# A change to a kernel

A Trainium2 kernel in raw Bass. Each change is traced through the code before it is run; then its result is given, and at the end why.

## The inputs

The reference program's inputs, by name, type and shape:

~~~text
x: float32 [8, 56, 128]
ctx_1024: float32 [8, 1500, 128]
mask_1x1xSxS2_ik1: int32 [1, 1, 56, 1500]
L0_xattn_Wq: float32 [128, 128]
L0_xattn_bq: float32 [128]
L0_xattn_Wk: float32 [128, 128]
L0_xattn_bk: float32 [128]
L0_xattn_Wv: float32 [128, 128]
L0_xattn_bv: float32 [128]
L0_xattn_Wo: float32 [128, 128]
L0_xattn_bo: float32 [128]
L0_ffn_wf: float32 [128, 128]
L0_ffn_uf: float32 [128, 128]
L0_ffn_bf: float32 [128]
L0_ffn_wi: float32 [128, 128]
L0_ffn_ui: float32 [128, 128]
L0_ffn_bi: float32 [128]
L0_ffn_wc: float32 [128, 128]
L0_ffn_uc: float32 [128, 128]
L0_ffn_bc: float32 [128]
L0_ffn_wo: float32 [128, 128]
L0_ffn_uo: float32 [128, 128]
L0_ffn_bo: float32 [128]
L0_ffn_in_c: float32 [128]
L1_xattn_w_q: float32 [128, 128]
L1_xattn_w_k: float32 [128, 128]
L1_xattn_w_v: float32 [128, 128]
L1_xattn_w_o: float32 [128, 128]
L1_xattn_b_o: float32 [128]
L1_ffn_Wg: float32 [128, 8]
L1_ffn_bg: float32 [8]
L1_ffn_W1: float32 [8, 128, 512]
L1_ffn_b1: float32 [8, 512]
L1_ffn_W2: float32 [8, 512, 128]
L1_ffn_b2: float32 [8, 128]
L2_xattn_Wq: float32 [128, 128]
L2_xattn_Wk: float32 [128, 128]
L2_ffn_task_ids: int32 [4]
L2_ffn_gw1: float32 [128, 256]
L2_ffn_gb1: float32 [256]
L2_ffn_gw2: float32 [256, 8]
L2_ffn_gb2: float32 [8]
L2_ffn_We1: float32 [8, 128, 256]
L2_ffn_be1: float32 [8, 256]
L2_ffn_We2: float32 [8, 256, 128]
L2_ffn_be2: float32 [8, 128]
L2_ffn_Ws1: float32 [128, 256]
L2_ffn_bs1: float32 [256]
L2_ffn_Ws2: float32 [256, 128]
L2_ffn_bs2: float32 [128]
L3_xattn_ln1_w: float32 [128]
L3_xattn_ln1_b: float32 [128]
L3_xattn_ln2_w: float32 [128]
L3_xattn_ln2_b: float32 [128]
L3_xattn_Wq: float32 [128, 1024]
L3_xattn_Wkv: float32 [128, 2048]
L3_xattn_Wo: float32 [1024, 128]
L3_ffn_W: float32 [128, 128]
L3_ffn_b: float32 [128]
L3_ffn_lora_down: float32 [4, 100]
L3_ffn_lora_up: float32 [50, 4]
L3_ffn_down_aux: float32 [100, 128]
L3_ffn_up_aux: float32 [128, 50]
~~~

## The kernel

This version passes the check below. Parts that the changes do not touch are left out, as marked.

~~~python
from contextlib import ExitStack
import concourse.bass as bass
from concourse import mybir
F32 = mybir.dt.float32
BF16 = mybir.dt.bfloat16
I32 = mybir.dt.int32
U32 = mybir.dt.uint32
ALU = mybir.AluOpType
ACT = mybir.ActivationFunctionType
X_AX = mybir.AxisListType.X
XY_AX = mybir.AxisListType.XY
NB, NQ, D = 8, 56, 128
T = NB * NQ
NK = 1500
CH, CK = 12, 125
NH, DH = 16, 8
PAIRS = NH // 2
# ... lines 18 to 21 left out
NEXP = 8
FF1, FF2 = 512, 256
TOPK = 32
NEG = -1.0e9
LOWEST = -3.0e38
SCALES = [1.0, 8.0 ** -0.5, 8.0 ** -0.5, 0.125]
PRIME = 1
UNIT = 8 * NQ
PAIR = 2 * NQ
VW = 1 + 2 * DH
BELOW = -3.0e38
WEIGHED = 4
PV_PRIME = 2
TR_PRIME = 4
TURNS = 3 * PAIRS
# ... lines 37 to 42 left out
UNITS = 2 * NB
# ... lines 44 to 53 left out
        self.base, self.k = base, 0
# ... lines 55 to 58 left out
MARKS = {0: 56, 1: 52, 3: 56}
class Ring:
    def __init__(self, base, skip):
        self.base, self.skip, self.k = base, skip % 4, 0
# ... lines 63 to 65 left out
def groups(chunks):
    return [list(range(g, min(g + GRP, chunks))) for g in range(0, chunks, GRP)]
# ... lines 68 to 71 left out
def megakernel(nc, A, scratch, out):
    ctx = ExitStack()
    with ctx:
        def sb(name, shape, dt=F32):
            return ctx.enter_context(nc.sbuf_tensor(name, shape, dt))
        sems = {}
        def S(name):
            if name not in sems:
                sems[name] = ctx.enter_context(nc.semaphore(name))
            return sems[name]
        X = sb("X", [NQ, NB, D])
        XN = sb("XN", [NQ, NB, D])
        XNT = sb("XNT", [D, T])
        ident = sb("ident", [128, 128])
        hmask = sb("hmask", [128, NH])
        pmask = sb("pmask", [128, 2])
# ... lines 88 to 108 left out
        YT = SUB[:, 0, :]
# ... lines 110 to 134 left out
        NAT = sb("NAT", [CK, CH, D])
        CT = sb("CT", [D, NK])
        KTT = sb("KTT", [D, 2, NK3])
        KT = KTT[:, 0, :]
        VV = sb("VV", [128, 2, (CH + 1) * PAIRS * VW])
        V = VV[:, 0, 0:(CH + 1) * D].rearrange("p (c d) -> p c d", d=D)
        VP = VV[:, :, 0:CH * PAIRS * VW].rearrange("p b (c j w) -> p b c j w", c=CH, j=PAIRS)
# ... lines 142 to 146 left out
        SU = ST[:, :, :].rearrange("p u (c n) -> p u c n", n=UNIT)
        flat = ST[:, :, :].rearrange("p u n -> p (u n)")
        RAW = flat[:, 0:11 * D].rearrange("p (n d) -> p n d", d=D)
        P = flat[:, 0:2 * NK].rearrange("p (r n) -> p r n", r=2)
        E = flat[:, 2 * NK:3 * NK]
        SC = flat[:, 3 * NK:5 * NK].rearrange("p (r n) -> p r n", r=2)
        PT = flat[:, 5 * NK:5 * NK + 2 * CH * 128].rearrange("p (r c n) -> p r c n", r=2, c=CH)
        XN2 = flat[0:NQ, 0:NB * D].rearrange("p (b d) -> p b d", d=D)
        MI = flat[0:NQ, 11 * D:11 * D + NK].bitcast(I32)
        MM = sb("MM", [128, NK], BF16)
# ... lines 157 to 160 left out
        SUMS = SUB[0:CK, 0:2, :]
# ... lines 162 to 164 left out
        rdu = sb("rdu", [PAIR, 4])
        rdv = sb("rdv", [PAIR, 4, 2])
        ZU = sb("ZU", [PAIR, PAIRS, 2, DH])
        ZS = sb("ZS", [128, 2, 128])
        Z = ZS[:, 0, :]
        ZT = ZS[:, 1, :]
        cstat = sb("cstat", [CK, CH, 6])
# ... lines 172 to 183 stand in the diff
        W3T = flat[:, 4096:7168]
        G3 = flat[:, 7168:9216].rearrange("p (h d) -> p h d", h=NH)
        wo3 = sb("wo3", [128, PAIRS, D])
        LT = sb("LT", [D, T])
        LN_ = sb("LN_", [NQ, NB, D])
        H = VV[:, 0, 0:3 * T].rearrange("p (r t) -> p r t", r=3)
        HG = KTT[:, 0, 0:3 * T].rearrange("p (r t) -> p r t", r=3)
        GH = E[:, 0:2 * T].rearrange("p (r t) -> p r t", r=2)
# ... lines 192 to 202 left out
        OU = LT[0:VW, :]
# ... lines 204 to 206 left out
        PS = ctx.enter_context(nc.psum_tensor("PS", [128, 4, 512], F32))
        TR = ctx.enter_context(nc.psum_tensor("TR", [128, 2, 512], F32))
        PO = ctx.enter_context(nc.psum_tensor("PO", [128, 512], F32))
        PM = ctx.enter_context(nc.psum_tensor("PM", [128, 512], F32))
# ... lines 211 to 214 left out
        WK = [wk[0][:, :], wk[1][:, :], tw["L2_xattn_Wk"]]
# ... lines 216 to 219 left out
        def stand(eng, sem, value):
            eng.wait_ge(sem, value)
            eng.sem_inc(S("turns"), 1)
# ... lines 223 to 225 left out
        def _(sp):
            sp.dma_start(X[:, :, :], A["x"].rearrange("b q d -> q b d")).then_inc(S("x_in"), 16)
            sp.dma_start(MI[:, :], A["mask_1x1xSxS2_ik1"][0, 0, :, :]).then_inc(S("mask_in"), 16)
            for layer in range(4):
                with sp.Fori(0, NB) as b:
                    if layer in (0, 2, 3):
# ... lines 232 to 236 left out
                        if layer:
                            sp.wait_ge(S(f"nat_used{[0, 0, 0, 2][layer]}"), NB + PRIME)
                        sp.dma_start(NAT[:, :, :], A["ctx_1024"][bass.ds(b, 1), :, :].rearrange(
                            "a (p c) d -> p (a c) d", c=CH)).then_inc(S(f"nat_in{layer}"), 16)
                    if layer in (1, 2):
                        sp.wait_ge(S("ct_saved"), 16 * NB + 16)
                        sp.wait_ge(S("ct_used0"), NB)
                        if layer == 2:
                            sp.wait_ge(S("ct_used1"), NB + PRIME)
                        stand(sp, S(("", "ct_used1", "k_ps2")[layer]), b + PRIME)
                        sp.dma_start(CT[:, :], scratch[bass.ds(b, 1), :, :].rearrange(
                            "a p n -> p (a n)")).then_inc(S(f"ct_in{layer}"), 16)
                    if layer == 0:
                        stand(sp, S("ct_made"), b + 1)
# ... lines 251 to 254 left out
            sp.wait_ge(S("out_saved"), 16)
            sp.wait_ge(S("ct_saved"), 16 * NB + 16)
        @block.gpsimd
        def _(pool):
            n = [0]
            def link(ins):
                n[0] += 1
# ... lines 262 to 268 stand in the diff
            pool.sem_inc(S("tr_ready2"), TR_PRIME)
            for layer in (0, 1, 3):
                pool.sem_inc(S(f"weighed{layer}"), WEIGHED)
                pool.sem_inc(S(f"out_made{layer}"), PRIME)
            link(pool.memset(ident[:, :], 0.0))
            link(pool.memset(ones[:, :], 1.0))
            link(pool.memset(esel[:, :, :], 0.0))
            link(pool.memset(epst[:, :], EPS))
            link(pool.memset(QB[:, :, :], 0.0))
            link(pool.memset(hmask[:, :], 1.0))
            link(pool.memset(pmask[:, :], 1.0))
            link(pool.affine_select(out=ident[:, :], in_=ident[:, :], compare_op=ALU.not_equal, fill=1.0,
                                    base=0, pattern=[[-1, 128]], channel_multiplier=1))
            link(pool.affine_select(out=esel[:, :, :], in_=esel[:, :, :], compare_op=ALU.not_equal, fill=1.0,
                                    base=0, pattern=[[-1, NEXP], [0, 128]], channel_multiplier=1))
            link(pool.memset(pm[:, :], 1.0))
            link(pool.memset(VV[:, :, :], 1.0))
            link(pool.memset(I8[:, :], 0.0))
            link(pool.memset(MM[:, :], 0.0))
            i8 = I8[:, :].rearrange("p (h q) -> p h q", q=NQ)
            link(pool.affine_select(out=i8, in_=i8, compare_op=ALU.not_equal, fill=1.0,
                                    base=0, pattern=[[0, 8], [-1, NQ]], channel_multiplier=1))
            for m, w, k in ((hmask, DH, NH), (pmask, HQ, 2), (pm, NQ, 2)):
                link(pool.affine_select(out=m[:, :], in_=m[:, :], compare_op=ALU.is_ge, fill=0.0,
                                        base=0, pattern=[[-w, k]], channel_multiplier=1))
                link(pool.affine_select(out=m[:, :], in_=m[:, :], compare_op=ALU.is_ge, fill=0.0,
                                        base=w - 1, pattern=[[w, k]], channel_multiplier=-1))
            link(pool.iota(iota8[:, :], pattern=[[1, NEXP]], base=0, channel_multiplier=0,
                           allow_small_or_imprecise_dtypes=True))
            pool.tensor_tensor(sel[:, :], ident[:, 0:NQ], ident[:, HQ:HQ + NQ], ALU.add).then_inc(S("const"), 1)
            def load(dst, src, name):
                pool.dma_start(dst, src, allow_slow_non_contiguous=True).then_inc(S(name), 16)
            def queries(layer):
                pool.wait_ge(S("q_ready"), layer + 1)
                with pool.Fori(0, NB // 2) as i:
                    for par in range(2):
                        stand(pool, S(f"weighed{layer}"), 2 * (2 * i + par) - 3 + WEIGHED)
                        pool.tensor_tensor(
# ... lines 307 to 310 left out
                            ALU.mult).then_inc(S(f"q_made{layer}"), 1)
# ... lines 312 to 345 left out
            for dst, src in ((ld_, "lora_down"), (lu_, "lora_up"), (da_, "down_aux"), (ua_, "up_aux")):
                load(dst, A[f"L3_ffn_{src}"], "w_lora")
            queries(1)
            pool.wait_ge(S("moe_done"), 1)
            load(w1b[:, 0:8, :], A["L2_ffn_We1"].rearrange("e p f -> p e f"), "w_moe2")
            load(w1b[:, 8, :], A["L2_ffn_Ws1"], "w_moe2")
# ... lines 352 to 358 stand in the diff
                    QB[:, :, 0:NQ],
# ... lines 360 to 373 stand in the diff
            pool.wait_ge(S("w_l3s"), 16 * 5)
            pool.wait_ge(S("xn_ready"), 8)
            link(pool.tensor_tensor(LN_[:, :, :], XN2[:, :, :],
                                    w2B[:, :].rearrange("p (a d) -> p a d", a=1).to_broadcast([NQ, NB, D]), ALU.mult))
            link(pool.tensor_tensor(LN_[:, :, :], LN_[:, :, :],
                                    b2B[:, :].rearrange("p (a d) -> p a d", a=1).to_broadcast([NQ, NB, D]), ALU.add))
            base = n[0]
            pool.wait_ge(S("lat_t"), 1)
            pool.wait_ge(S("q3_ready"), NH)
            with pool.Fori(0, NB // 2) as i:
                for par in range(2):
                    b = 2 * i + par
                    stand(pool, S("weighed3"), 2 * b - 3 + WEIGHED)
                    pool.tensor_copy(KTT[:, par, NK:NK3], LT[:, bass.ds(b * NQ, NQ)]).then_inc(S("v3_ready"), 1)
                    pool.tensor_copy(QP[:, par, :].rearrange("p (h q) -> p h q", q=NQ),
                                     Q3[:, :, bass.ds(b * NQ, NQ)]).then_inc(S("v3_ready"), 1)
                    stand(pool, S("weighed3"), 2 * b - 2 + WEIGHED)
# ... lines 391 to 393 left out
                    pool.tensor_tensor(V3[0:CK, par, 0:CH, :], NAT[:, :, :],
                                       w1B[0:CK, :].rearrange("p (a d) -> p a d", a=1).to_broadcast([CK, CH, D]),
                                       ALU.mult).then_inc(S("pool_step"), 1)
                    pool.wait_ge(S("pool_step"), b + base + 1)
                    pool.tensor_tensor(V3[0:CK, par, 0:CH, :], V3[0:CK, par, 0:CH, :],
                                       b1B[0:CK, :].rearrange("p (a d) -> p a d", a=1).to_broadcast([CK, CH, D]),
                                       ALU.add).then_inc(S("v3_ready"), 1)
        @block.tensor
        def _(pe):
            def ln_pe(k, src):
                pe.wait_ge(S("xn_ready"), k + 1)
                for b in range(NB):
                    mm = pe.transpose(PM[:, b * NQ:(b + 1) * NQ], src[:, b, :], ident[0:NQ, 0:NQ])
                mm.then_inc(S("xnt_ps"), 1)
                pe.wait_ge(S("xnt_ready"), k + 1)
            def unit_pe(layer):
# ... lines 410 to 419 left out
                def prepare(ring, b, what):
                    for kind, g in what:
# ... lines 422 to 428 left out
                        if kind == "ct" or kind == "xt":
                            n = 4 if kind == "ct" else 3
                            for i in range(n):
                                mm = pe.transpose(o[:, i * CK:(i + 1) * CK], NAT[:, n * g + i, :], ident[0:CK, 0:CK])
                        elif kind == "kt":
                            if layer == 0 and g == 0:
                                pe.wait_ge(S("ct_made"), b + 1)
                            mm = pe.matmul(o[:, 0:500], WK[layer], CT[:, g * 500:(g + 1) * 500],
                                           start=True, stop=True)
                        else:
                            n = CH // len(values)
                            for i in range(n):
                                c = n * g + i
                                mm = pe.matmul(o[0:CK, i * D:(i + 1) * D], CT[:, c * CK:(c + 1) * CK],
# ... lines 443 to 461 left out
                def weigh(u, b, up, par, p):
                    o = (PO, PM)[up]
                    if layer == 3 and p == 0:
                        pe.wait_ge(S("v3_ready"), 4 * b + 4 + PRIME)
                    pe.wait_ge(S(f"exp_made{layer}"), 3 * u + p + 1)
                    cs = [4 * p, 4 * p + 1, 4 * p + 2, 4 * p + 3] + ([CH] if p == 2 and chunks > CH else [])
                    if layer == 3:
                        for c in cs:
                            mm = pe.matmul(o[:, 0:UNIT], V3[0:size(c), par, c, :], SU[0:size(c), up, c, :],
                                           start=(c == 0), stop=(c == chunks - 1))
                    else:
                        for i in range(4):
                            for c in cs:
                                mm = pe.matmul(o[0:VW, i * PAIR:(i + 1) * PAIR],
                                               VP[0:CK, par, c, 4 * up + i, :],
                                               SU[0:CK, up, c, i * PAIR:(i + 1) * PAIR],
                                               start=(c == 0 and i == 0), stop=(c == CH - 1 and i == 3),
                                               skip_group_check=True)
                    if p == 2:
                        mm.then_inc(S(f"weighed{layer}"), 1)
                def sums_turn(u, up):
                    if layer == 3:
                        pe.wait_ge(S("sums_made3"), u + 1)
                        mm = pe.matmul(TR[:, 0, 0:UNIT], ones[0:CK, :], SUMS[:, up, :], start=True, stop=True)
                    else:
                        stand(pe, S(f"raw_out{layer}"), u + 1)
                        for i in range(4):
                            mm = pe.transpose(TR[0:PAIR, 0, i * VW:(i + 1) * VW], OU[:, i * PAIR:(i + 1) * PAIR],
                                              ident[0:VW, 0:VW])
                    mm.then_inc(S(f"sums_turned{layer}"), 1)
                def project_turn(b):
                    pe.wait_ge(out_made, 2 * b + 2 + PRIME)
# ... lines 494 to 496 left out
                def project(b):
# ... lines 498 to 504 left out
                    else:
                        for h in range(NH):
                            mm = pe.matmul(y, O3[:, h, :], M3[:, h, :], start=(h == 0), stop=(h == NH - 1))
                        mm.then_inc(S(f"y_ready{layer}"), 1)
                def first_scores_wait(done, b):
                    pe.wait_ge(used, done)
                    if layer == 3:
                        pe.wait_ge(S("v3_ready"), 4 * b + 2 + PRIME)
                    else:
                        pe.wait_ge(S(f"q_made{layer}"), b + 1)
                def slot(ring, i, s):
                    u, b, bn, bp = 4 * i + s, 2 * i + s // 2, 2 * i + (s + 1) // 2, 2 * i + (s - 1) // 2
                    first, last = isinstance(u, int) and u == 0, isinstance(u, int) and u == UNITS - 1
                    drain = isinstance(u, int) and u == UNITS
                    ready = isinstance(u, int) and u < 3
                    def part(p):
                        if not first:
                            weigh(u - 1, bp, (s - 1) % 2, ((s - 1) // 2) % 2, p)
                    def scores(c):
                        if not (last or drain):
                            score(ring, c, ((s + 1) // 2) % 2, (s + 1) % 2)
                    part(0)
                    if not drain:
                        if not first:
                            pe.wait_ge(out_made, u - 1 + PRIME)
                        maxima_turn(u, s % 2)
                        if s % 2 and not last:
                            first_scores_wait(ring.base + ring.k, bn)
                        scores(0)
                        scores(1)
                        maxima_spread(u)
                        scores(2)
                        scores(3)
# ... lines 538 to 547 stand in the diff
                    part(2)
                    scores(8)
                    scores(9)
                    if not first:
                        if not drain and s % 2 and not ready:
                            pe.wait_ge(S(f"tail{layer}"), b + PRIME)
                        if drain:
                            pe.wait_ge(out_made, u - 1 + PRIME)
                        sums_turn(u - 1, (s - 1) % 2)
                    for c in range(10, chunks):
                        scores(c)
                    if prep:
                        prepare(ring, b + 1, late if s % 2 == 0 else values)
                    if drain:
# ... lines 562 to 571 left out
                n0, turn = ring.k, per_turn(layer)
                assert n0 == ahead(layer)
                with pe.Fori(0, NB // 2 - 1) as i:
                    ring = Ring(i * turn + n0, n0)
                    for s in range(2, 6):
                        slot(ring, i, s)
                    assert ring.k == turn
                ring = Ring((NB // 2 - 1) * turn + n0, n0)
                for s in range(2, 5):
                    slot(ring, NB // 2 - 1, s)
                pe.wait_ge(S(f"tail{layer}"), NB + PRIME)
            def top_pe():
                def keys(b):
                    pe.wait_ge(S("ct_in2"), 16 * (b + 1))
                    pe.wait_ge(S("scores_out"), PAIRS * b + PRIME)
                    for n in range(3):
                        mm = pe.matmul(PS[:, n, 0:500], WK[2], CT[:, n * 500:(n + 1) * 500],
                                       start=True, stop=True)
                    mm.then_inc(S("k_ps2"), 1)
                def scores(b, j):
                    if j == 0:
                        pe.wait_ge(S("qb_ready2"), b + 1)
                        pe.wait_ge(S("k_ready2"), b + 1)
                    else:
                        pe.wait_ge(S("scores_out"), PAIRS * b + j + PRIME)
                    for n in range(3):
# ... lines 598 to 645 stand in the diff
            for i in range(len(RAWS)):
                if i >= 4:
                    pe.wait_ge(S("tw_ready"), i - 3)
                pe.transpose(PS[:, i % 4, 0:128], RAW[:, i, :], ident[:, :]).then_inc(S("tw_ps"), 1)
            pe.wait_ge(S("tw_ready"), len(RAWS))
            def project_q(layer):
                pe.matmul(PM[:, 0:T], WQ[layer], XNT[:, :], start=True, stop=True)\
# ... lines 653 to 655 left out
            pe.matmul(PO[0:1, 0:D], colat["bv"], wo[0][:, :], start=True, stop=False)
            pe.matmul(PO[0:1, 0:D], ones[0:1, 0:1], rbo0, start=False, stop=True).then_inc(S("bvo_ps"), 1)
# ... lines 658 to 663 left out
            for t in range(NB):
                pe.wait_ge(S("c_ready"), t + 1)
                for g, n_ in enumerate(("f", "i", "c")):
                    o = PS[:, t % 2, g * NQ:(g + 1) * NQ]
                    pe.matmul(o, tw[f"L0_ffn_w{n_}"], XNT[:, t * NQ:(t + 1) * NQ], start=True, stop=False)
                    mm = pe.matmul(o, tw[f"L0_ffn_u{n_}"], cst[:, t % 2, :], start=False, stop=True)
                mm.then_inc(S("z_gates"), 1)
            pe.wait_ge(S("c_ready"), NB + 1)
            for t in range(NB):
# ... lines 673 to 675 left out
                mm = pe.matmul(o, ones[0:1, 0:NQ], rbos, start=False, stop=True)
            mm.then_inc(S("h_ps"), 1)
# ... lines 678 to 682 left out
            def moe_pe(which):
                blocks = moe_blocks(which)
                w1, w2, b2 = (w1a, w2a, b2a) if which == 0 else (w1b, w2b, b2b)
                if which == 0:
                    pe.wait_ge(S("w_moe1"), 16 * 6)
                    for b in range(NB):
                        o = PO[0:NQ, b * NEXP:(b + 1) * NEXP]
                        pe.matmul(o, XNT[:, b * NQ:(b + 1) * NQ], wg1[:, :], start=True, stop=False)
                        mm = pe.matmul(o, ones[0:1, 0:NQ], grow[:, 0, :], start=False, stop=True)
                else:
                    pe.wait_ge(S("w_moe2"), 16 * 12)
                    for k in range(2):
                        mm = pe.matmul(PS[:, k, 0:T], gw1[:, k * 128:(k + 1) * 128], XNT[:, :],
                                       start=True, stop=True)
                    mm.then_inc(S("gh_ps"), 1)
                    pe.wait_ge(S("gh_ready"), 2)
                    for b in range(NB):
# ... lines 700 to 702 left out
                        mm = pe.matmul(o, ones[0:1, 0:NQ], grow[:, 1, :], start=False, stop=True)
                mm.then_inc(S("lg_ps"), 1)
                pe.wait_ge(S("gate_ready"), which + 1)
                for b in range(NB):
                    mm = pe.transpose(PO[0:NEXP, b * NQ:(b + 1) * NQ], gt[:, b, :], ident[0:NQ, 0:NQ])
                mm.then_inc(S("gt_ps"), 1)
                pe.wait_ge(S("gt_ready"), which + 1)
                done = len(moe_blocks(0)) if which else 0
# ... lines 711 to 797 left out
        def _(act):
# ... lines 799 to 810 left out
            def unit_act(layer):
# ... lines 812 to 819 left out
                def prepare(ring, b, par, what):
# ... lines 821 to 840 left out
                    if what == values and layer < 2:
                        act.wait_ge(used, ring.base + ring.k)
                        act.nop().then_inc(S(f"ct_used{layer}"), 1)
                def copy_out(ring, c, vp):
                    o = bank(ring)
                    act.activation(SU[0:size(c), vp, c, :], o[0:size(c), 0:UNIT], ACT.Copy).then_inc(used, 1)
                def exps(u, up, p):
                    act.wait_ge(S(f"shifted{layer}"), 3 * u + p + 1)
                    w = SU[0:CK, up, 4 * p:4 * p + 4, :]
                    ins = act.activation(w, w, ACT.Exp, scale=SCALES[layer])
                    if p == 2 and chunks > CH:
                        w = SU[0:NQ, up, CH, :]
                        ins = act.activation(w, w, ACT.Exp, scale=SCALES[layer])
                    ins.then_inc(S(f"exp_made{layer}"), 1)
                def slot(ring, i, s):
                    u, b, par = 4 * i + s, 2 * i + s // 2, (s // 2 + 1) % 2
                    last = isinstance(u, int) and u == UNITS - 1
# ... lines 858 to 862 left out
                    def turned(b):
                        act.wait_ge(S(f"zt_ps{layer}"), b + 1)
                        act.activation(ZT[:, 0:PAIR], TR[:, 0, 0:PAIR], ACT.Copy).then_inc(S(f"zt_ready{layer}"), 1)
# ... lines 866 to 897 left out
                n0, turn = ring.k, per_turn(layer)
                assert n0 == ahead(layer)
                with act.Fori(0, NB // 2 - 1) as i:
                    ring = Ring(i * turn + n0, n0)
                    for s in range(2, 6):
                        slot(ring, i, s)
                ring = Ring((NB // 2 - 1) * turn + n0, n0)
                for s in range(2, 5):
                    slot(ring, NB // 2 - 1, s)
            def top_act():
                def keys_out(b):
                    act.wait_ge(S("k_ps2"), b + 1 + PRIME)
                    act.activation(KT[:, 0:NK], PS[:, 0:3, 0:500], ACT.Copy).then_inc(S("k_ready2"), 1)
# ... lines 911 to 938 stand in the diff
            act.wait_ge(S("w_l0"), 16 * 8)
            act.wait_ge(S("bvo_ps"), 1)
            act.activation(rbv, PO[0:1, 0:D], ACT.Copy).then_inc(S("bvo_made"), 1)
            ln_act(0)
            q_act(0)
            unit_act(0)
            ln_act(1)
            act.wait_ge(S("w_col"), 16 * 11)
            for t in range(NB):
# ... lines 948 to 950 left out
                act.activation(gates[:, 0, :], z_[:, 0:NQ], ACT.Sigmoid, bias=colat["bf"]).then_inc(S("g_ready"), 1)
                act.activation(gates[:, 1, :], z_[:, NQ:2 * NQ], ACT.Sigmoid, bias=colat["bi"]).then_inc(S("g_ready"), 1)
                act.activation(gates[:, 2, :], z_[:, 2 * NQ:3 * NQ], ACT.Tanh, bias=colat["bc"]).then_inc(S("g_ready"), 1)
            act.wait_ge(S("h_ps"), 1)
            act.activation(XN[:, :, :], TR[0:NQ, :, :], ACT.Tanh).then_inc(S("h_ready"), 1)
# ... lines 956 to 958 left out
            def moe_act(which):
                blocks = moe_blocks(which)
                done = len(moe_blocks(0)) if which else 0
# ... lines 962 to 969 left out
                act.activation(ex[:, :, :], dl[:, :, :], ACT.Exp).then_inc(S("ex_ready"), 1)
                act.wait_ge(S("gt_ps"), which + 1)
                act.activation(GT[:, :], PO[0:NEXP, 0:T], ACT.Copy).then_inc(S("gt_ready"), 1)
                for i, (e, k) in enumerate(blocks):
                    act.wait_ge(S("up_ps"), done + i + 1)
                    if i >= 3:
                        act.wait_ge(S("hg_ready"), done + i - 2)
                    act.activation(H[:, i % 3, :], PS[:, i % 4, 0:T], func,
                                   bias=b1[:, e * blocks_per(which) + k:e * blocks_per(which) + k + 1])\
                       .then_inc(S("gelu_ready"), 1)
                act.wait_ge(S("down_ps"), done + len(blocks))
                act.activation(YT[:, :], PM[:, 0:T], ACT.Copy).then_inc(S("yt_ready"), 1)
# ... lines 982 to 992 left out
            for h in range(NH):
                act.wait_ge(S("gm_ps"), 2 * h + 1)
                act.activation(G3[:, h, :], PS[:, h % 2, 0:D], ACT.Copy).then_inc(S("gm_ready"), 1)
                act.wait_ge(S("gm_ps"), 2 * h + 2)
                act.activation(M3[:, h, :], PS[:, 2 + h % 2, 0:D], ACT.Copy).then_inc(S("gm_ready"), 1)
# ... lines 998 to 1005 left out
            act.activation(crs[:, :], cmv[:, :, 1], ACT.Sqrt, bias=epst[0:CK, :]).then_inc(S("cstd_ready"), 1)
# ... lines 1007 to 1022 left out
        def _(dve):
            n = [0]
            chain = Count.sem = S("dve_step")
            def link(ins):
                n[0] += 1
                ins.then_inc(chain, 1)
                dve.wait_ge(chain, n[0])
# ... lines 1030 to 1044 left out
            def unit_dve(layer):
# ... lines 1046 to 1113 left out
                def output(cnt, u, up):
                    dve.wait_ge(S(f"sums_turned{layer}"), u + 1)
                    if layer == 3:
                        o = (PO, PM)[up][:, 0:UNIT]
                        dve.wait_ge(chain, cnt.mark(dve.reciprocal(RB[:, :], TR[:, 0, 0:UNIT])))
                        dve.wait_ge(S("weighed3"), u + 1 + WEIGHED)
                        dve.tensor_tensor(O3[:, 8 * up:8 * up + 8, :],
                                          o.rearrange("p (h q) -> p h q", q=NQ),
                                          RB[:, :].rearrange("p (h q) -> p h q", q=NQ), ALU.mult)\
                           .then_inc(out_made, 1)
                        return
                    ov = TR[0:PAIR, 0, 0:4 * VW].rearrange("p (j w) -> p j w", w=VW)
                    dve.wait_ge(chain, cnt.mark(dve.reciprocal(
                        rdu[:, :].rearrange("p (j a) -> p j a", a=1), ov[:, :, 0:1])))
                    dve.wait_ge(chain, cnt.mark(dve.tensor_tensor(
                        rdv[:, :, :], rdu[:, :].rearrange("p (j a) -> p j a", a=1).to_broadcast([PAIR, 4, 2]),
                        pm[:, :].rearrange("p (a h) -> p a h", a=1).to_broadcast([PAIR, 4, 2]), ALU.mult)))
                    dve.tensor_tensor(ZU[:, 4 * up:4 * up + 4, :, :],
                                      ov[:, :, 1:VW].rearrange("p j (h d) -> p j h d", d=DH),
                                      rdv[:, :, :].rearrange("p j (h a) -> p j h a", a=1)
                                      .to_broadcast([PAIR, 4, 2, DH]), ALU.mult).then_inc(out_made, 1)
                def add(b):
                    dve.wait_ge(S(f"y_ready{layer}"), b + 1)
                    xb = X[:, bass.ds(b, 1), :].rearrange("p a d -> p (a d)")
                    dve.tensor_tensor(xb, TR[0:NQ, 0, 128:256], xb, ALU.add).then_inc(S(f"tail{layer}"), 1)
                def slot(cnt, ring, i, s):
                    u, b = 4 * i + s, 2 * i + s // 2
                    first, last = isinstance(u, int) and u == 0, isinstance(u, int) and u == UNITS - 1
                    drain = isinstance(u, int) and u == UNITS
                    ready = isinstance(u, int) and u < 3
# ... lines 1144 to 1148 left out
                    if drain:
# ... lines 1150 to 1191 left out
                base, n0, turn = n[0] + cnt.k, ahead(layer), per_turn(layer)
                assert prep0 + ring.k == n0
                marks = MARKS[layer]
                with dve.Fori(0, NB // 2 - 1) as i:
                    cnt, ring = Count(i * marks + base), Ring(i * turn + n0, 0)
                    for s in range(2, 6):
                        slot(cnt, ring, i, s)
                    assert cnt.k == marks, (layer, cnt.k)
                last_turn = NB // 2 - 1
                cnt, ring = Count(last_turn * marks + base), Ring(last_turn * turn + n0, 0)
                for s in range(2, 5):
                    slot(cnt, ring, last_turn, s)
                n[0] = last_turn * marks + base + cnt.k
# ... lines 1205 to 1278 stand in the diff
            dve.wait_ge(S("mask_in"), 16)
            dve.tensor_scalar(MM[0:NQ, :].rearrange("q (c p) -> q c p", c=CH),
                              MI[:, :].rearrange("q (p c) -> q c p", c=CH), 0.0, BELOW,
                              ALU.is_equal, ALU.mult).then_inc(S("mask_made"), 1)
            dve.wait_ge(S("mask_made"), 1)
            dve.wait_ge(S("x_in"), 16)
            ln_dve(0, X, XN)
# ... lines 1286 to 1289 left out
            dve.tensor_scalar(cst[:, 0, :], ones[:, 0:NQ], colat["in_c"], None, ALU.mult).then_inc(S("c_ready"), 1)
            dve.wait_ge(S("c_ready"), 1)
            for t in range(NB):
                dve.wait_ge(S("g_ready"), 3 * t + 3)
                dve.tensor_tensor(gtmp[:, 0, :], gates[:, 0, :], cst[:, t % 2, :], ALU.mult)
                link(dve.tensor_tensor(gtmp[:, 1, :], gates[:, 1, :], gates[:, 2, :], ALU.mult))
                dve.tensor_tensor(cst[:, (t + 1) % 2, :], gtmp[:, 0, :], gtmp[:, 1, :], ALU.add)\
# ... lines 1297 to 1299 left out
            link(dve.tensor_tensor(X[:, :, :], X[:, :, :], XN[:, :, :], ALU.add))
# ... lines 1301 to 1303 left out
            def moe_dve(which):
                blocks = moe_blocks(which)
                done = len(moe_blocks(0)) if which else 0
                dve.wait_ge(S("lg_ps"), which + 1)
                link(dve.tensor_copy(lg[:, :, :], PO[0:NQ, 0:NB * NEXP]))
                for b in range(NB):
                    ins = dve.max(top[:, b, :], lg[:, b, :])
                link(ins)
                for b in range(NB):
                    ins = dve.max_index(tidx[:, b, :], top[:, b, :], lg[:, b, :])
# ... lines 1314 to 1327 left out
                dve.tensor_tensor(gt[:, :, :], gt[:, :, :], gt2[:, :, :], ALU.add).then_inc(S("gate_ready"), 1)
                per = blocks_per(which)
                for i, (e, k) in enumerate(blocks):
                    dve.wait_ge(S("gelu_ready"), done + i + 1)
                    if i >= 3:
                        dve.wait_ge(S("down_ps"), done + i - 2)
# ... lines 1334 to 1382 left out
~~~

## The check

Each version is built for the chip and then run in the instruction-level simulator with its race detector on. The run must end, and the outputs must be finite and agree with the reference within bounds. A version can fail by a data race, a semaphore race, a deadlock, NaN or inf, wrong values, a read of memory that it has not written, or a refusal by the build. The simulator fills memory that was never written with NaN and refuses most reads of bytes that still belong to an earlier tile. The race detector takes semaphore waits and drains, with what follows from them, as order. Queue order serves between TensorE's matmuls and transposes, except in the row-tile case below; on another engine it does not order a compute instruction's write after an earlier compute instruction's read, whatever the distance. It also counts as data races, when nothing orders them, two engines on one PSUM bank and 32-partition quadrant, reads included; two matmuls from different row tiles of one tiling mode into one bank and quadrant; and two Pool instructions in which different Q7 cores both read or both write the same 16 partitions, the cores being counted from each operand's start partition. A wait on an engine's compute instruction covers its earlier compute instructions. Most reads of SBUF or PSUM bytes last written under another tensor's name are refused, padding included.

## Change 1, to the kernel above

~~~diff
--- before.py
+++ after.py
@@ -172,12 +172,11 @@
         cmv = sb("cmv", [CK, NB * CH, 2])
         cmvb = sb("cmvb", [CK, CH, 2])
         crs = sb("crs", [CK, NB * CH])
-        rm = sb("rm", [128, PAIRS])
         nb = sb("nb", [128, PAIRS])
-        den = sb("den", [128, PAIRS])
         rden = sb("rden", [128, PAIRS])
         rdm = sb("rdm", [128, PAIRS, 2])
-        m8 = sb("m8", [128, TOPK])
+        m8 = sb("m8", [128, 2, TOPK])
+        OR = sb("OR", [128, PAIRS * VW])
         M3 = big[:, 0:2048].rearrange("p (h d) -> p h d", h=NH)
         Q3 = big[:, 2048:9216].rearrange("p (h t) -> p h t", h=NH)
         W3r = flat[:, 1024:4096]
@@ -262,7 +261,7 @@
                 ins.then_inc(S("pool_step"), 1)
                 pool.wait_ge(S("pool_step"), n[0])
             for name in ("nat_used0", "nat_used2", "v3_ready", "xt_made", "ct_used1", "k_ps2", "scores_out",
-                         "tail2", "tr_used2", "tail0", "tail1", "tail3"):
+                         "tail2", "tr_used2", "p_ready2", "tail0", "tail1", "tail3"):
                 pool.sem_inc(S(name), PRIME)
             pool.sem_inc(S("ct_saved"), 16)
             pool.sem_inc(S("pv_ready2"), PV_PRIME)
@@ -352,7 +351,7 @@
             load(w2b[:, 0:8, :, :], A["L2_ffn_We2"].rearrange("e (k p) d -> p e k d", p=128), "w_moe2")
             load(w2b[:, 8, :, :], A["L2_ffn_Ws2"].rearrange("(k p) d -> p k d", p=128), "w_moe2")
             load(gw1, A["L2_ffn_gw1"], "w_moe2")
-            def operands(b):
+            def top_queries(b):
                 if not isinstance(b, int):
                     stand(pool, S("s_ready2"), PAIRS * b)
                 pool.tensor_tensor(
@@ -360,14 +359,26 @@
                     QT[:, bass.ds(b * NQ, NQ)].rearrange("p (a q) -> p a q", a=1).to_broadcast([D, NH, NQ]),
                     hmask[:, :].rearrange("p (h a) -> p h a", a=1).to_broadcast([D, NH, NQ]),
                     ALU.mult).then_inc(S("qb_ready2"), 1)
-                pool.wait_ge(S("nat_in2"), 16 * (b + 1))
-                if not isinstance(b, int):
-                    stand(pool, S("pv_ready2"), PAIRS * b + PV_PRIME)
-                pool.tensor_copy(V[0:CK, 0:CH, :], NAT[:, :, :]).then_inc(S("nat_used2"), 1)
+            def weights(b, j):
+                stand(pool, S("cut_ready"), b * PAIRS + j + 1)
+                pool.tensor_scalar(P[:, j % 2, :], SC[:, j % 2, :], m8[:, j % 2, TOPK - 1:TOPK], None,
+                                   ALU.is_ge).then_inc(S("reached"), 1)
+                stand(pool, S("reached"), b * PAIRS + j + 1)
+                stand(pool, S("e_ready"), b * PAIRS + j + 1)
+                pool.tensor_tensor(P[:, j % 2, :], P[:, j % 2, :], E[:, :], ALU.mult).then_inc(S("p_ready2"), 1)
             pool.wait_ge(S("q_ready"), 3)
-            operands(0)
+            top_queries(0)
+            pool.memset(VP[:, 0, :, :, 0:1], 1.0).then_inc(S("ones_made"), 1)
+            for j in range(PAIRS - 2):
+                weights(0, j)
             with pool.Fori(1, NB) as b:
-                operands(b)
+                top_queries(b)
+                weights(b - 1, PAIRS - 2)
+                weights(b - 1, PAIRS - 1)
+                for j in range(PAIRS - 2):
+                    weights(b, j)
+            weights(NB - 1, PAIRS - 2)
+            weights(NB - 1, PAIRS - 1)
             pool.wait_ge(S("moe_done"), 2)
             load(W3r[:, 0:1024], A["L3_xattn_Wq"], "w_l3")
             load(W3r[:, 1024:3072], A["L3_xattn_Wkv"], "w_l3")
@@ -538,10 +549,12 @@
                         if s % 2 and not ready:
                             project_turn(b - 1)
                     part(1)
-                    if s % 2 and not ready:
+                    scores(4)
+                    scores(5)
+                    if not drain and s % 2 and not ready:
                         project(b - 1)
-                    for c in range(4, 8):
-                        scores(c)
+                    scores(6)
+                    scores(7)
                     prep = not (last or drain) and not (isinstance(b, int) and b == NB - 1)
                     if prep and s % 2 == 0:
                         prepare(ring, b + 1, early)
@@ -598,48 +611,57 @@
                         mm = pe.matmul(PS[:, n, 0:500], QB[:, 2 * j:2 * j + 2, :], KT[:, n * 500:(n + 1) * 500],
                                        start=True, stop=True)
                     mm.then_inc(S("s_ready2"), 1)
-                def turn_batch(b, last):
-                    k, at = [0], []
-                    def turn(j, cs):
-                        i = k[0]
-                        k[0] += 1
+                def weigh(b, j):
+                    def turn(g):
+                        i = 3 * j + g
                         stand(pe, S("tr_used2"), b * TURNS + (i - 1 if i >= 2 else 0) + PRIME)
-                        for n, c in enumerate(cs):
+                        for n, c in enumerate(groups(CH)[g]):
                             mm = pe.transpose(TR[0:CK, i % 2, n * 128:(n + 1) * 128],
                                               P[:, j % 2, c * CK:(c + 1) * CK], ident[:, :])
                         mm.then_inc(S("tr_ready2"), 1)
-                        at.append(k[0])
-                    def gather(j, g):
-                        pe.wait_ge(S("tr_used2"), b * TURNS + at[3 * j + g] + PRIME)
+                    def gather(g):
+                        pe.wait_ge(S("tr_used2"), b * TURNS + 3 * j + g + 1 + PRIME)
                         for c in groups(CH)[g]:
-                            mm = pe.matmul(PO[:, j * 16:(j + 1) * 16], PT[0:CK, j % 2, c, :],
-                                           V[0:CK, c, 16 * j:16 * j + 16], start=(c == 0), stop=(c == CH - 1))
+                            mm = pe.matmul(PO[:, j * VW:(j + 1) * VW], PT[0:CK, j % 2, c, :],
+                                           VP[0:CK, 0, c, j, :], start=(c == 0), stop=(c == CH - 1))
                         return mm
-                    for j in range(PAIRS):
-                        if j < PAIRS - 1:
-                            scores(b, j + 1)
-                        elif not last:
-                            scores(b + 1, 0)
-                        if j == PAIRS - 2 and not last:
-                            keys(b + 1)
-                        if j == 0:
-                            pe.wait_ge(S("nat_used2"), b + 1 + PRIME)
-                        pe.wait_ge(S("p_ready2"), b * PAIRS + j + 1)
-                        turn(j, groups(CH)[0])
-                        for g in range(1, 3):
-                            turn(j, groups(CH)[g])
-                            gather(j, g - 1)
-                        gather(j, 2).then_inc(S("pv_ready2"), 1)
-                    assert k[0] == TURNS
+                    if j == 0:
+                        pe.wait_ge(S("nat_used2"), b + 1 + PRIME)
+                        if not isinstance(b, int) or b:
+                            pe.wait_ge(S("raw_out2"), b)
+                    pe.wait_ge(S("p_ready2"), b * PAIRS + j + 1 + PRIME)
+                    turn(0)
+                    for g in range(1, 3):
+                        turn(g)
+                        gather(g - 1)
+                    gather(2).then_inc(S("pv_ready2"), 1)
+                def add_heads(b):
                     pe.wait_ge(S("z_ready2"), b + 1)
-                    pe.wait_ge(S("tail2"), b + PRIME)
                     pe.matmul(PM[0:NQ, 128:256], sel[:, :], Z, start=True, stop=True)\
                       .then_inc(S("y_ready2"), 1)
+                def step(b, j):
+                    last = isinstance(b, int) and b == NB - 1
+                    if j + 2 < PAIRS:
+                        scores(b, j + 2)
+                    elif not last:
+                        scores(b + 1, j + 2 - PAIRS)
+                    weigh(b, j)
+                    if j == PAIRS - 3 and not last:
+                        keys(b + 1)
                 keys(0)
                 scores(0, 0)
+                scores(0, 1)
+                step(0, 0)
+                step(0, 1)
                 with pe.Fori(0, NB - 1) as b:
-                    turn_batch(b, False)
-                turn_batch(NB - 1, True)
+                    for j in range(2, PAIRS):
+                        step(b, j)
+                    step(b + 1, 0)
+                    step(b + 1, 1)
+                    add_heads(b)
+                for j in range(2, PAIRS):
+                    step(NB - 1, j)
+                add_heads(NB - 1)
                 pe.wait_ge(S("tail2"), NB + PRIME)
             pe.wait_ge(S("const"), 1)
             pe.wait_ge(S("w_raw"), 16 * len(RAWS))
@@ -911,28 +933,53 @@
                 def scores_out(b, j):
                     act.wait_ge(S("s_ready2"), PAIRS * b + j + 1)
                     act.activation(SC[:, j % 2, :], PS[:, 0:3, 0:500], ACT.Copy).then_inc(S("scores_out"), 1)
-                def turn_batch(b, last):
-                    for j in range(PAIRS):
-                        act.wait_ge(S("max_ready2"), b * PAIRS + j + 1)
-                        act.activation(E[:, :], SC[:, j % 2, :], ACT.Exp, bias=nb[:, j:j + 1],
-                                       scale=SCALES[2]).then_inc(S("e_ready"), 1)
-                        if j < PAIRS - 1:
-                            scores_out(b, j + 1)
-                        elif not last:
-                            scores_out(b + 1, 0)
-                        if j == PAIRS - 2 and not last:
-                            keys_out(b + 1)
-                        act.wait_ge(S("pv_ready2"), b * PAIRS + j - 1 + PV_PRIME)
-                        for g in range(3):
-                            k = 3 * j + g
-                            act.wait_ge(S("tr_ready2"), b * TURNS + k + 1 + TR_PRIME)
-                            act.activation(PT[0:CK, j % 2, 4 * g:4 * g + 4, :], TR[0:CK, k % 2, 0:4 * 128],
-                                           ACT.Copy).then_inc(S("tr_used2"), 1)
+                def values_in(b):
+                    act.wait_ge(S("nat_in2"), 16 * (b + 1))
+                    act.activation(VP[0:CK, 0, :, :, 1:VW], NAT[:, :, :].rearrange("p c (j w) -> p c j w", j=PAIRS),
+                                   ACT.Copy).then_inc(S("nat_used2"), 1)
+                def exps(b, j):
+                    act.wait_ge(S("max_ready2"), b * PAIRS + j + 1)
+                    act.wait_ge(S("p_ready2"), b * PAIRS + j + PRIME)
+                    act.activation(E[:, :], SC[:, j % 2, :], ACT.Exp, bias=nb[:, j:j + 1],
+                                   scale=SCALES[2]).then_inc(S("e_ready"), 1)
+                def step(b, j):
+                    last = isinstance(b, int) and b == NB - 1
+                    if j + 1 < PAIRS:
+                        exps(b, j + 1)
+                    elif not last:
+                        exps(b + 1, 0)
+                    if j + 2 < PAIRS:
+                        scores_out(b, j + 2)
+                    elif not last:
+                        scores_out(b + 1, j + 2 - PAIRS)
+                    act.wait_ge(S("pv_ready2"), b * PAIRS + j - 1 + PV_PRIME)
+                    for g in range(3):
+                        k = 3 * j + g
+                        act.wait_ge(S("tr_ready2"), b * TURNS + k + 1 + TR_PRIME)
+                        act.activation(PT[0:CK, j % 2, 4 * g:4 * g + 4, :], TR[0:CK, k % 2, 0:4 * 128],
+                                       ACT.Copy).then_inc(S("tr_used2"), 1)
+                    if j == PAIRS - 3 and not last:
+                        keys_out(b + 1)
+                    if j == PAIRS - 1:
+                        act.wait_ge(S("pv_ready2"), (b + 1) * PAIRS + PV_PRIME)
+                        act.activation(OR[:, :], PO[:, 0:PAIRS * VW], ACT.Copy).then_inc(S("raw_out2"), 1)
+                        if not last:
+                            values_in(b + 1)
                 keys_out(0)
                 scores_out(0, 0)
+                exps(0, 0)
+                scores_out(0, 1)
+                act.wait_ge(S("ones_made"), 1)
+                values_in(0)
+                step(0, 0)
+                step(0, 1)
                 with act.Fori(0, NB - 1) as b:
-                    turn_batch(b, False)
-                turn_batch(NB - 1, True)
+                    for j in range(2, PAIRS):
+                        step(b, j)
+                    step(b + 1, 0)
+                    step(b + 1, 1)
+                for j in range(2, PAIRS):
+                    step(NB - 1, j)
             for i in range(len(RAWS)):
                 act.wait_ge(S("tw_ps"), i + 1)
                 act.activation(TW[:, i, :], PS[:, i % 4, 0:128], ACT.Copy).then_inc(S("tw_ready"), 1)
@@ -1205,74 +1252,76 @@
                 dve.wait_ge(S(f"tail{layer}"), NB + PRIME)
                 dve.wait_ge(chain, n[0])
             def top_dve():
-                marks = 7 * PAIRS + 2
-                def tile(b, j, base, tail):
+                marks = 6 * PAIRS + 2
+                def tile(b, j, base, tail=None, part=None):
                     k = [0]
-                    sc, w = SC[:, j % 2, :], P[:, j % 2, 0:NK]
-                    def link2(ins, between=None):
+                    sc, w, top8 = SC[:, j % 2, :], P[:, j % 2, 0:NK], m8[:, j % 2, :]
+                    def then(ins, between=None):
                         k[0] += 1
                         mine = k[0]
                         ins.then_inc(chain, 1)
-                        if between is not None and tail is not None:
+                        if between:
                             between()
                         stand(dve, chain, base + mine)
                     def sums():
-                        dve.wait_ge(S("p_ready2"), PAIRS * (tail + 1))
+                        dve.wait_ge(S("raw_out2"), tail + 1)
                         k[0] += 1
-                        dve.reciprocal(rden[:, :], den[:, :]).then_inc(chain, 1)
+                        dve.reciprocal(rden[:, :].rearrange("p (j a) -> p j a", a=1), orv[:, :, 0:1])\
+                           .then_inc(chain, 1)
                     def spread():
-                        dve.wait_ge(chain, base + 2)
+                        dve.wait_ge(chain, base + 7)
                         k[0] += 1
-                        dve.tensor_tensor(
-                            rdm[:, :, :], rden[:, :].rearrange("p (j a) -> p j a", a=1).to_broadcast([128, PAIRS, 2]),
-                            pmask[:, :].rearrange("p (a h) -> p a h", a=1).to_broadcast([128, PAIRS, 2]),
-                            ALU.mult).then_inc(chain, 1)
-                    def outputs():
-                        dve.wait_ge(chain, base + 4)
-                        output(tail)
-                    between = [spread, outputs, lambda: add(tail)]
+                        spread_sums().then_inc(chain, 1)
                     stand(dve, S("scores_out"), PAIRS * b + j + 1 + PRIME)
-                    link2(dve.max(m8[:, 0:8], sc), sums)
-                    dve.tensor_scalar(nb[:, j:j + 1], m8[:, 0:1], -SCALES[2], None, ALU.mult)\
+                    stand(dve, S("tr_ready2"), 3 * (PAIRS * b + j - 1) + TR_PRIME)
+                    then(dve.max(top8[:, 0:8], sc))
+                    dve.tensor_scalar(nb[:, j:j + 1], top8[:, 0:1], -SCALES[2], None, ALU.mult)\
                        .then_inc(S("max_ready2"), 1)
-                    stand(dve, S("tr_ready2"), 3 * (PAIRS * b + j - 1) + TR_PRIME)
                     for r in range(1, TOPK // 8):
-                        link2(dve.match_replace(out=w, in_to_replace=m8[:, 8 * r - 8:8 * r],
-                                                in_values=sc if r == 1 else w, imm_value=LOWEST), between[r - 1])
-                        link2(dve.max(m8[:, 8 * r:8 * r + 8], w))
-                    dve.wait_ge(S("e_ready"), PAIRS * b + j + 1)
-                    dve.scalar_tensor_tensor(out=w, in0=sc, scalar=m8[:, TOPK - 1:TOPK], in1=E[:, :],
-                                             op0=ALU.is_ge, op1=ALU.mult, accum_out=den[:, j:j + 1])\
-                       .then_inc(S("p_ready2"), 1)
+                        then(dve.match_replace(out=w, in_to_replace=top8[:, 8 * r - 8:8 * r],
+                                               in_values=sc if r == 1 else w, imm_value=LOWEST),
+                             sums if part == 0 and r == 3 else
+                             (lambda: output(tail, base)) if part == 1 and r == 1 else
+                             (lambda: add(tail)) if part == 1 and r == 3 else None)
+                        if r < TOPK // 8 - 1:
+                            then(dve.max(top8[:, 8 * r:8 * r + 8], w))
+                    dve.max(top8[:, TOPK - 8:TOPK], w).then_inc(S("cut_ready"), 1)
+                    if part == 0:
+                        spread()
                     return k[0]
-                def output(b):
-                    dve.wait_ge(S("pv_ready2"), (b + 1) * PAIRS + PV_PRIME)
+                orv = OR[:, :].rearrange("p (j w) -> p j w", w=VW)
+                def spread_sums():
+                    return dve.tensor_tensor(
+                        rdm[:, :, :], rden[:, :].rearrange("p (j a) -> p j a", a=1).to_broadcast([128, PAIRS, 2]),
+                        pmask[:, :].rearrange("p (a h) -> p a h", a=1).to_broadcast([128, PAIRS, 2]), ALU.mult)
+                def output(b, done):
+                    dve.wait_ge(chain, done)
                     dve.tensor_tensor(
-                        Z.rearrange("p (h d) -> p h d", d=DH),
-                        PO[:, 0:128].rearrange("p (h d) -> p h d", d=DH),
-                        rdm[:, :, :].rearrange("p j h -> p (j h)").rearrange("p (h a) -> p h a", a=1)
-                        .to_broadcast([128, NH, DH]), ALU.mult).then_inc(S("z_ready2"), 1)
+                        Z.rearrange("p (j h d) -> p j h d", h=2, d=DH),
+                        orv[:, :, 1:VW].rearrange("p j (h d) -> p j h d", d=DH),
+                        rdm[:, :, :].rearrange("p j (h a) -> p j h a", a=1).to_broadcast([128, PAIRS, 2, DH]),
+                        ALU.mult).then_inc(S("z_ready2"), 1)
                 def add(b):
                     dve.wait_ge(S("y_ready2"), b + 1)
                     xb = X[:, bass.ds(b, 1), :].rearrange("p a d -> p (a d)")
                     dve.tensor_tensor(xb, PM[0:NQ, 128:256], xb, ALU.add).then_inc(S("tail2"), 1)
-                n[0] += tile(0, 0, n[0], None)
+                n[0] += tile(0, 0, n[0])
+                n[0] += tile(0, 1, n[0])
                 base = n[0]
                 with dve.Fori(0, NB - 1) as b:
                     k = 0
-                    for j in range(1, PAIRS):
-                        k += tile(b, j, b * marks + (base + k), None)
-                    k += tile(b + 1, 0, b * marks + (base + k), b)
+                    for j in range(2, PAIRS):
+                        k += tile(b, j, b * marks + (base + k))
+                    k += tile(b + 1, 0, b * marks + (base + k), b, 0)
+                    k += tile(b + 1, 1, b * marks + (base + k), b, 1)
                     assert k == marks
                 n[0] += (NB - 1) * marks
-                for j in range(1, PAIRS):
-                    n[0] += tile(NB - 1, j, n[0], None)
-                dve.wait_ge(S("p_ready2"), PAIRS * NB)
-                link(dve.reciprocal(rden[:, :], den[:, :]))
-                link(dve.tensor_tensor(
-                    rdm[:, :, :], rden[:, :].rearrange("p (j a) -> p j a", a=1).to_broadcast([128, PAIRS, 2]),
-                    pmask[:, :].rearrange("p (a h) -> p a h", a=1).to_broadcast([128, PAIRS, 2]), ALU.mult))
-                output(NB - 1)
+                for j in range(2, PAIRS):
+                    n[0] += tile(NB - 1, j, n[0])
+                dve.wait_ge(S("raw_out2"), NB)
+                link(dve.reciprocal(rden[:, :].rearrange("p (j a) -> p j a", a=1), orv[:, :, 0:1]))
+                link(spread_sums())
+                output(NB - 1, n[0])
                 add(NB - 1)
                 dve.wait_ge(S("tail2"), NB + PRIME)
             dve.wait_ge(S("const"), 1)
~~~

### Trace

1. Hunks in order.
 - SBUF: `rm` and `den` go, `m8` becomes `[128, 2, TOPK]`, and `OR` `[128, PAIRS * VW]` (264 fp32) is new.
 - Primes: `p_ready2` joins the names primed by 1.
 - Pool, layer 2: `operands` becomes `top_queries`; a memset of the ones column of `VP` and `weights` (writes `P`, increments `reached` and `p_ready2`) are new.
 - PE `slot`: `project(b - 1)` moves after `scores(4)`, `scores(5)` and gains `not drain`.
 - PE `top_pe`: scores run two tiles ahead, `weigh` writes `PO` in columns of 33, and `add_heads(b)` moves after `step(b + 1, 1)`.
 - ACT `top_act`: `values_in`, `exps`, the `OR` copy (`raw_out2`), and exps one tile ahead.
 - DVE `top_dve`: the fused product goes, `cut_ready` is new, and the previous batch's reciprocal, spread, output and add are placed in tiles (b+1, 0) and (b+1, 1).

2. Space and layout. `OR` adds 1056 bytes per partition, `m8` 128, and two small tensors leave; the total cannot be formed from the printed lines. `PO[:, j * VW:(j + 1) * VW]` ends at 8*33 = 264 of 512 fp32, one bank. `VP[0:CK, 0, c, j, :]` has column 0 from the Pool memset and 1:33 from `values_in`. Is column 0 there before the first gather? ACT waits `ones_made` before `values_in(0)`, and PE waits `nat_used2`, so that closes. Pool touches only SBUF here.

3. `slot` move. In the printed calls a drain has s = 4, so `s % 2` is already 0 and the new `not drain` changes nothing. Moving `project` behind two score chunks depends on the ACT `slot` order, which is left out; no fault can be claimed from it.

4. Tile number t = 8b + j; `P` and `m8` slots. Can DVE tile t overwrite slot t % 2 too soon? It stands on `tr_ready2` at 3*(t-1) + 4: t = 0 wants 1 and t = 1 wants 4, both primed; t = 2 wants 7, the three transposes of tile 0. Those transposes waited for the product of tile 0, which came after Pool's reads of `m8` and `SC`. Pool's first write of `P` waits `cut_ready`, after DVE's last max over `w`. The in-place product stands on `reached`. These accesses are ordered.

5. `SC` and `E`. Does `scores_out(t + 2)` overwrite `SC` while Pool reads tile t? ACT's step first runs `exps(t + 1)`, which waits `p_ready2` >= t + 2 = prime 1 plus products 0..t. That product followed `reached`, `cut_ready` and `e_ready` of t, so every reader has ended. The same wait frees the single `E`. For t = 0, `exps(0, 0)` wants 1, the prime.

6. `PO`, `OR`, `PT`. ACT copies `PO` after `pv_ready2` >= 8(b+1) + 2, all eight tiles of batch b. PE's next `weigh(b + 1, 0)` waits `raw_out2` >= b + 1. The `PT` wait for tile t is t - 1 + 2, so gathers 0..t-2 are over. The next `OR` write follows tile (b+1, 7), whose `cut_ready` covers DVE's earlier reads of `OR`.

7. DVE counts. A plain tile has max, mr1, max, mr2, max, mr3 on the chain = 6; the last max goes to `cut_ready`. Part 0 adds reciprocal (7) and spread (8). Eight tiles give 48 + 2 = 50 = `marks`. `spread` waits base + 7, the reciprocal. In part 1 `output(tail, base)` waits the incoming base, which includes the spread. The counting holds.

8. The removed `tail2` wait before the `PM` matmul. Could `add_heads(b)` collide with `add(b - 1)` reading `PM`? It waits `z_ready2` >= b + 1, from `output(b)`, later on DVE's queue than `add(b - 1)`; a wait on an engine's compute instruction covers its earlier compute instructions, so this is ordered.

9. Progress across the batch turn, with b = 0. ACT's step (0, 7) runs `exps(1, 0)`, needing `max_ready2` 9, which DVE gives before tile (1, 0)'s mr1. It then finishes batch 0 and increments `raw_out2` to 1. DVE's `sums` in tile (1, 0) waits for just that and passes. The tile ends with `cut_ready` = 9.

10. DVE tile (1, 1), `part == 1`, `tail` = 0. After mr1, `output(0, base)` gives `z_ready2` = 1. After mr3, `between()` calls `add(0)`, which waits `y_ready2` >= 1. Only then come `stand(dve, chain, ...)` and `dve.max(top8[:, TOPK - 8:TOPK], w).then_inc(S("cut_ready"), 1)`. So `cut_ready` stays at 9 until `y_ready2` reaches 1.

11. Who raises `y_ready2`? Only `add_heads(b)` in `top_pe`; the prime lists, printed whole, do not name it. In PE's loop body `add_heads(0)` is issued after `step(b + 1, 1)`, that is after `weigh(1, 1)`. That waits `p_ready2` >= 8 + 1 + 1 + PRIME = 11. After tiles 0..8 the count is 1 + 9 = 10, so the product of tile 9 is needed.

12. Can Pool make that product early? `weights(1, 1)` begins with `stand(pool, S("cut_ready"), b * PAIRS + j + 1)` = 10, and the count is 9. The tenth increment is the DVE max of step 10, behind `add(0)`. The circle is DVE `add(0)` on PE `add_heads(0)`, PE `weigh(1, 1)` on Pool product 9, and Pool on DVE `cut_ready` 10.

13. Does any queue get round it? DVE takes its wait in program order before the last max, and PE's blocking `wait_ge(S("p_ready2"), ...)` sits in the stream before `add_heads`; the reorder window the Trainium skill describes for TensorE pulls only weight loads ahead, not matmuls. ACT's step (1, 1) runs `exps(1, 2)`, which also wants `p_ready2` for tile 9, so it joins the wait. No timing avoids the cycle.

14. Forecast: the buffer hand-overs traced before the batch turn are all ordered, and none of them fails earlier. The first trip of the layer 2 loop is expected to stop for ever with DVE in `add(0)`, PE in `weigh(1, 1)` and Pool in `weights(1, 1)`, on every schedule. The remaining doubt is in lines left out.

Verdict before the run: it deadlocks (chance of passing: 4 in 100).

### Result

The version deadlocked.

~~~text
DeadlockException: Deadlock detected!
simulate(): machine quiescent with 5 timeline(s) still parked — deadlock:
  Core 0: DVE waits for PE, PE waits for PL, PL waits for DVE.
  The program has branches, so an instruction said to be still to come may never run.
  Core 0: DVE is stuck at I-11017 (FusedRegOps, just before kernel.py:1307): y_ready2 (Sem208) is 0 and must be >= 1. PE I-3698 (Matmult, kernel.py:640) would add 1, but comes 30 instructions after I-3659, where PE is stuck; 1 more instruction would add to it.
  Core 0: PE is stuck at I-3659 (EventSemaphore, just before kernel.py:619): p_ready2 (Sem122) is 10 and must be >= 11. PL I-432 (TensorTensor, kernel.py:368) adds 1 on each pass of its loop, and PL is stuck in that loop at I-456; 9 more instructions would add to it.
  Core 0: PL is stuck at I-456 (EventSemaphore, just before kernel.py:364): cut_ready (Sem150) is 9 and must be >= 10. DVE I-9138 (Max, kernel.py:1288) adds 1 on each pass of its loop, and DVE is stuck in that loop at I-11017; 13 more instructions would add to it.
  Core 0: ACT is stuck at I-6520 (EventSemaphore, just before kernel.py:943): max_ready2 (Sem238) is 10 and must be >= 11. DVE I-9112 (TensorScalarPtr, kernel.py:1278) adds 1 on each pass of its loop, and DVE is stuck in that loop at I-11017; 13 more instructions would add to it.
  Core 0: SP is stuck at I-99 (EventSemaphore, just before kernel.py:238): nat_used2 (Sem110) is 3 and must be >= 4. ACT I-6496 (Activation, kernel.py:938) adds 1 on each pass of its loop, and ACT is stuck in that loop at I-6520.
~~~

## Trying a fix

Steps 10 to 13 found this circle: DVE parks on `y_ready2` 0 of 1, PE on `p_ready2` 10 of 11, Pool on `cut_ready` 9 of 10. A repair must issue `add_heads(b)` before `weigh(b + 1, 1)`; delaying DVE's `add` past `cut_ready` would still leave ACT's `exps(1, 2)` blocking `tr_used2`.

~~~diff
--- before.py
+++ after.py
@@ -658,6 +658,6 @@
                         step(b, j)
                     step(b + 1, 0)
+                    add_heads(b)
                     step(b + 1, 1)
-                    add_heads(b)
                 for j in range(2, PAIRS):
                     step(NB - 1, j)
~~~

After `step(b + 1, 0)`, `add_heads(b)` waits only for `z_ready2`, which DVE gives after the first match_replace of tile (b+1, 1). The scores of that tile were issued in `step(b, 7)`, so no wait leads back to PE. `PM` and `Z` stay ordered by `z_ready2` and `y_ready2`, and no count changes. The remaining risk is a race or wrong value that the deadlock hid, perhaps in left-out lines of layer 3; it weighs little. Chance of passing: 85 in 100.

The patched version passed the check.

The run confirms that the circle is open and that nothing it hid fails the check; the patched version was not run on a chip. The patch cures the fault, and gives up issuing `scores(b + 1, 3)` ahead of the output matmul. "A repair must issue `add_heads(b)` before `weigh(b + 1, 1)`" is too strong: by the printed waits, `add` moved behind the `max_ready2` increment of tile (b+1, 2) would also open it.

## Why change 1 failed

The rule comes from the code and the message: queues whose unmet waits form a circle never move, whatever the timing.

Before the change DVE made the product itself, and PE issued the output matmul after all of batch b and before the `p_ready2` wait of the next tile.

A chip would likely hang too (not run): the Trainium skill's page on debugging hangs names an unsatisfiable set of semaphore waits as a cause.

The trace in hindsight. The forecast was right, by the true cause; steps 10 to 12 decided it. Steps 1 and 2 have false numbers: they take `VW` as 33, but `VW = 1 + 2 * DH` with `DH` 8 is 17, so `OR` has 136 fp32 (544 bytes per partition), the `PO` slices end at column 136 of 512, and `values_in` fills columns 1:17. The one-bank conclusion holds and the cause is untouched. In step 13 `exps(1, 2)` does need `p_ready2` for tile 9, but ACT parks one line earlier, at its `max_ready2` wait. The result settles the progress claimed in step 9: `raw_out2` was met, and DVE reached tile (1, 1). Step 3 rested on left-out lines; the patched version keeps that move of `project` and passes, which settles it for the check.

To carry over. When part of a tile's work moves to another engine and a queue runs tiles ahead, list the waits that stand before each increment on every queue, and check that the previous batch's output matmul is issued before any wait on its queue whose increment depends, through any of the queues, on that output.
